# A change to a kernel

A Trainium2 kernel in raw Bass. Each change is traced through the code before it is run; then its result is given, and at the end why.

## The inputs

From the reference program:

~~~python
kernel_name = 'mk_audio_tower_d2_tok_audfeat256_r4_098c61'
~~~

The reference program's inputs, by name, type and shape:

~~~text
x: float32 [32, 375, 64]
L0_tok_w: float32 [5, 1, 64]
L0_tok_b: float32 [64]
L0_tok_gamma: float32 [64]
L0_tok_beta: float32 [64]
L0_tok_alpha: float32 [64]
L0_attn_Wq: float32 [64, 256]
L0_attn_Wk: float32 [64, 256]
L0_attn_Wv: float32 [64, 256]
L0_attn_Wo: float32 [256, 64]
L0_attn_bo: float32 [64]
L0_ffn_hl_w: float32 [4, 16, 64]
L0_ffn_hl_b: float32 [4, 16]
L0_ffn_wq: float32 [4, 4, 16, 16]
L0_ffn_wk: float32 [4, 16, 16]
L0_ffn_wv: float32 [4, 16, 16]
L0_ffn_gate_w: float32 [4, 4, 64]
L0_ffn_gate_b: float32 [4, 4]
L0_ffn_ln_g: float32 [16]
L0_ffn_ln_b: float32 [16]
L0_ffn_fc1_w: float32 [16, 16]
L0_ffn_fc1_b: float32 [16]
L0_ffn_fc2_w: float32 [16, 16]
L0_ffn_fc2_b: float32 [16]
L0_ffn_fnorm_g: float32 [16]
L0_ffn_fnorm_b: float32 [16]
L0_ffn_fgate_w: float32 [4, 64]
L1_attn_Wqkv: float32 [192, 64]
L1_attn_bqkv: float32 [192]
L1_attn_Wproj: float32 [64, 64]
L1_attn_bproj: float32 [64]
L1_attn_temperature: float32 [1, 8, 1, 1]
L1_ffn_gamma: float32 [64]
L1_ffn_beta: float32 [64]
L1_ffn_Wr: float32 [64, 8]
L1_ffn_br: float32 [8]
L1_ffn_W1: float32 [8, 64, 128]
L1_ffn_b1: float32 [8, 128]
L1_ffn_W2: float32 [8, 128, 64]
L1_ffn_b2: float32 [8, 64]
~~~

## The kernel

This version passes the check below. Parts that the changes do not touch are left out, as marked.

~~~python
from contextlib import ExitStack
import numpy as np
import concourse.bass as bass
from concourse import mybir
F32 = mybir.dt.float32
BF16 = mybir.dt.bfloat16
U32 = mybir.dt.uint32
ALU = mybir.AluOpType
ACT = mybir.ActivationFunctionType
AX = mybir.AxisListType
B, T_IN, C = 32, 375, 64
TAPS, STRIDE = 5, 2
N = (T_IN + STRIDE - 1) // STRIDE
PAD = ((N - 1) * STRIDE + TAPS - T_IN) // 2
P = N // 2
HALVES = 2
# ... lines 17 to 24 left out
NH, NE, D = 4, 4, 16
TH, TD = 8, 8
E, HID = 8, 128
# ... lines 28 to 36 left out
for _name, _cols in [
# ... lines 38 to 42 left out
    ("gamma", C), ("beta", C), ("br", E), ("w1", E * HID), ("wr", E), ("b1", E), ("w2", E * C),
# ... lines 44 to 47 left out
def build(nc, x_t, tok_w, weights, out):
    with ExitStack() as ctx:
        def sb(name, shape, dt=F32):
            return ctx.enter_context(nc.sbuf_tensor(name, shape, dt))
        stream = sb("stream", [P, TILES, C])
        wsb = sb("wsb", [128, W_COLS])
        ident = sb("ident", [128, 128])
# ... lines 55 to 58 left out
        w_parts = sb("w_parts", [128, 3, E * (HID + 1)], BF16)
# ... lines 60 to 62 left out
        env = dict(nc=nc, stream=stream, w=w, ident=ident, identb=identb, ones=ones,
# ... lines 64 to 75 left out
def tokenizer(env, x_t, tok_w, weights, wsb):
    nc, stream, w_parts = env["nc"], env["stream"], env["w_parts"]
    ident, identb, ones, neg_half = env["ident"], env["identb"], env["ones"], env["neg_half"]
# ... lines 79 to 82 left out
    with ExitStack() as ctx:
        def sb(name, shape, dt=F32):
            return ctx.enter_context(nc.sbuf_tensor("tok_" + name, shape, dt))
# ... lines 86 to 89 left out
        par = sb("par", [128, TOK_COLS])
# ... lines 91 to 108 left out
        rest = sb("rest", [128, E * (HID + 1)])
# ... lines 110 to 118 left out
        turned, stored, parts_set = sem("turned"), sem("stored"), sem("parts_set")
# ... lines 120 to 133 left out
        def _(pool):
            nc.gpsimd.memset(block_mean[:], 1.0 / C).then_inc(const_set, 1)
            nc.gpsimd.memset(ident[:], 0.0).then_inc(const_set, 1)
# ... lines 137 to 140 left out
            for m, n in ((ident, 128), (identb, P)):
# ... lines 142 to 165 left out
            whole = wsb[:, start:start + E * (HID + 1)]
# ... lines 167 to 175 left out
        def _(pe):
# ... lines 177 to 186 left out
            def turn(c):
                pe.wait_ge(out_ready, c + 1)
                for k in range(BANKS):
                    need(pe, stored, BANKS * (c - 1) + k + 1)
                    for q in range(2):
                        for h in range(HALVES):
                            dst = TP[0:P, k, q * 256:(q + 1) * 256].rearrange("p (b h c) -> p b h c", b=2, h=HALVES)[:, :, h, :]
                            last = nc.tensor.transpose(dst, act_out[c % 2][:, 2 * k + q, h * P:(h + 1) * P], ident[:])
# ... lines 195 to 202 left out
        def _(act):
# ... lines 204 to 216 left out
            def store(c):
                for k in range(BANKS):
                    act.wait_ge(turned, BANKS * c + k + 1)
                    first_tile = (c * CP + 2 * k) * 2 * HALVES
                    nc.scalar.activation(stream[:, first_tile:first_tile + 8, :].rearrange("p t c -> p (t c)"),
                                         TP[0:P, k, :], ACT.Copy).then_inc(stored, 1)
# ... lines 223 to 316 left out
def need(eng, sem, value):
    if not (isinstance(value, int) and value <= 0):
        eng.wait_ge(sem, value)
def alibi_attention(env):
    nc, stream, w = env["nc"], env["stream"], env["w"]
    ident, neg_half, w_parts = env["ident"], env["neg_half"], env["w_parts"]
# ... lines 323 to 331 left out
    with ExitStack() as ctx:
        def sb(name, shape, dt=F32):
            return ctx.enter_context(nc.sbuf_tensor("al_" + name, shape, dt))
        def two(name, shape, dt=F32):
            return [sb(f"{name}{i}", shape, dt) for i in range(2)]
# ... lines 337 to 371 left out
        X = psum("X", [128, 512])
        names = """consts table_set stats_ready settled var_set rstd_ready xn_ready
            x_full out_used xT_used v_used k_used q_used kpad_ready r_full r_used shift_full shift_used t_full t_used
            causal_done o_full o_used dve_step""".split()
# ... lines 376 to 381 left out
        def valid(r):
            return not isinstance(r, int) or 0 <= r < B
# ... lines 384 to 405 left out
        def _(pool):
# ... lines 407 to 420 left out
            def constants():
# ... lines 422 to 438 left out
                const(nc.gpsimd.tensor_copy(eye[:], ident[:]))
# ... lines 440 to 492 left out
        def _(pe):
# ... lines 494 to 560 left out
            def project_qk(name, x):
                return [(X[:, g * N:(g + 1) * N], w(name, C)[:, g * 128:(g + 1) * 128], x[:, 0:N], True, True)
                        for g in range(U)]
            def body(t, par):
# ... lines 565 to 572 left out
                if valid(t - 5):
                    pe.wait_ge(sem["o_used"], U * (t - 5 + 1))
                    fill(t, "out", [(X[0:P, h * C:(h + 1) * C], onT[odd][:, g, h * P:(h + 1) * P],
# ... lines 576 to 579 left out
                if valid(t - 1):
                    pe.wait_ge(sem["xn_ready"], t)
                    fill(t, "xT", [(X[0:C, h * P:(h + 1) * P], xn[:, h, :], ident[0:P, 0:P], True, True)
# ... lines 583 to 585 left out
                if valid(t - 2):
                    pe.wait_ge(sem["xT_used"], t - 1)
                    fill(t, "v", [(X[:, s * 256:(s + 1) * 256], xT[par][:, QB * s:QB * s + 128], w("wv", C), True, True)
# ... lines 589 to 604 left out
        def _(act):
# ... lines 606 to 616 left out
            def body(t, par):
# ... lines 618 to 633 left out
                if valid(t - 1):
# ... lines 635 to 637 left out
                    nc.scalar.activation(xT[odd][:, 0:N], X[0:C, 0:N], ACT.Copy).then_inc(sem["xT_used"], 1)
                if valid(t - 2):
                    act.wait_ge(sem["x_full"], x_full(t, "v"))
                    need(act, sem["o_full"], U * (t - 3))
                    nc.scalar.activation(flat(v[par][:]), X[:, :], ACT.Copy).then_inc(sem["v_used"], 1)
# ... lines 643 to 646 left out
                if valid(t - 1):
                    act.wait_ge(sem["x_full"], x_full(t, "k"))
                    need(act, sem["t_full"], U * (t - 2))
                    nc.scalar.activation(kT[odd][:, :, 0:N], X[:, 0:U * N].rearrange("p (g n) -> p g n", g=U), ACT.Copy)\
# ... lines 651 to 653 left out
                if valid(t - 1):
                    act.wait_ge(sem["x_full"], x_full(t, "q"))
                    need(act, sem["r_full"], 4 * (t - 2))
                    for dst in (qTb[odd][:, :, 0:N], qT[odd][:]):
                        nc.scalar.activation(dst, X[:, 0:U * N].rearrange("p (g n) -> p g n", g=U), ACT.Copy,
# ... lines 659 to 661 left out
        def _(dve):
# ... lines 663 to 679 left out
            def maxima(r, g):
# ... lines 681 to 683 left out
                nc.vector.tensor_reduce(negmaxA[g][:, 0::32], R[:, 0, :].rearrange("p (n s) -> p n s", n=QUAD), AX.X, ALU.max,
                                        negate=True).then_inc(sem["r_used"], 1)
                dve.wait_ge(sem["r_full"], 2 * u + 2)
                nc.vector.tensor_reduce(negmaxB[g][:, 32:97:64], R[:, 1, 0:PAIRED * N].rearrange("p (j s) -> p j s", j=PAIRED),
                                        AX.X, ALU.max, negate=True).then_inc(sem["r_used"], 1)
# ... lines 689 to 696 left out
            def add_out(b):
                dve.wait_ge(sem["x_full"], x_full(b + 5, "out"))
                bo = w("bo", P).unsqueeze(1).broadcast_to([P, HALVES, C])
                steps.link(nc.vector.tensor_tensor(added[:], X[0:P, 0:HALVES * C].rearrange("p (h c) -> p h c", h=HALVES), bo,
# ... lines 701 to 726 left out
def expert_attention(env):
    nc, stream, w = env["nc"], env["stream"], env["w"]
    ident, identb, neg_half = env["ident"], env["identb"], env["neg_half"]
# ... lines 730 to 741 left out
    with ExitStack() as ctx:
        def sb(name, shape, dt=F32):
            return ctx.enter_context(nc.sbuf_tensor("ex_" + name, shape, dt))
        def two(name, shape, dt=F32):
            return [sb(f"{name}{i}", shape, dt) for i in range(2)]
# ... lines 747 to 779 left out
        mixed = sb("mixed", [P, HALVES, NE, NH, D])
# ... lines 781 to 797 left out
        X = psum("X", [128, 512])
        names = """consts stats_set settled aggregate stats_ready var_set rstd_ready xn_ready
            xT_full xT_used sx_full sx_used k_full k_used kb01_full kb01_used kb23_full kb23_used q01_full q01_used q23_full q23_used v_full v_used m_used
            pickA_full pickA_used pickB_full pickB_used znT_full znT_used fc1_full fc1_used fc2_full fc2_used fg_full
            fg_used r_full r_used tA_full tA_used tB_full tB_used causal_done o_full o_used gate_ready gexp_ready gs_ready mixed_ready
            z_centred sq_ready zvar_ready zrstd_ready zn_ready h1m_ready fgate_ready fexp_ready dve_step""".split()
# ... lines 804 to 807 left out
        def valid(r):
            return not isinstance(r, int) or 0 <= r < B
        def row_halves(r):
            return stream[:, bass.ds(r * HALVES, HALVES), :]
# ... lines 812 to 837 left out
        def _(pool):
# ... lines 839 to 849 left out
            const(nc.gpsimd.tensor_copy(eye[:], ident[:]))
# ... lines 851 to 877 left out
            def body(t, par):
                for e in range(NE):
                    r = t - TAIL - 1
                    if e == 0 and valid(r):
                        pool.wait_ge(sem["gs_ready"], r + 1)
                        for h in range(HALVES):
                            nc.gpsimd.tensor_tensor(mixed[:, h], outs[:, h],
# ... lines 885 to 908 left out
        def _(pe):
# ... lines 910 to 916 left out
            def by_halves(rows, cols, lhs, rhs):
                return [(X[0:rows, h * cols:(h + 1) * cols], lhs(h), rhs(h)) for h in range(HALVES)]
            def projections(which):
                return [(X[:, i * N:(i + 1) * N], ewqb[:, n * 128:(n + 1) * 128], sxb[:])
                        for i, n in enumerate(which)]
            def padded_keys(which):
                return [(X[:, i * N:(i + 1) * N], ewkb[:, n, :], sxb[:]) for i, n in enumerate(which)]
            def picks(par, cols):
                return [(X[0:P, i * PICK:(i + 1) * PICK], oT[par][:, i, cols], w("pick")[:, i * PICK:(i + 1) * PICK])
# ... lines 926 to 997 left out
            def body(t, par):
                rf, ru, rt, rm, rn, rl = t - FRONT, t - UNIT, t - TAIL, t - MLP, t - FIN, t - LAST
                odd = 1 - par
                for e in range(NE):
# ... lines 1002 to 1018 left out
                    if e == 0 and valid2(rm):
                        pe.wait_ge(sem["zn_ready"], rm + 1)
                        fill(t, "znT", by_halves(128, P, lambda h: zn[odd][:, h].rearrange("p a c -> p (a c)"),
                                                 lambda h: ident[0:P, 0:P]))
# ... lines 1023 to 1025 left out
                    if e == 3 and valid(rf):
                        fill(t, "k", [(X[:, 0:N], w("ewk"), sxT[odd][:, 0:N])])
                    if valid(fr):
                        max_scores(fr, fpar, fe)
                    if e == 0 and valid(rf):
                        pe.wait_ge(sem["xn_ready"], rf + 1)
                        fill(t, "xT", by_halves(C, P, lambda h: xn[:, h, :], lambda h: ident[0:P, 0:P]))
                    if e == 1 and valid(rf):
                        fill(t, "q01", projections((0, 1)))
                    if e == 2 and valid(rm):
                        pe.wait_ge(sem["znT_used"], rm + 1)
                        fill(t, "fc1", [(X[:, 0:N], w("fc1"), znT[odd][:])])
# ... lines 1038 to 1043 left out
                    if e == 0 and valid(rf):
                        pe.wait_ge(sem["xT_used"], rf + 1)
                        fill(t, "sx", [(X[:, 0:N], w("hl_t", C), xT[:])])
# ... lines 1047 to 1050 left out
                    if e == 3 and valid(rf):
                        fill(t, "v", [(X[:, 0:C], sxT[odd][:, 0:K0], w("ewv")),
                                      (X[:, C:2 * C], sxT[odd][:, QB:NP], w("ewv"))])
# ... lines 1054 to 1056 left out
        def _(act):
            def used(name, dst, rows, cols, func=ACT.Copy, **kw):
                src = X[rows, cols]
# ... lines 1060 to 1062 left out
            def body(t, par):
# ... lines 1064 to 1066 left out
                for e in range(NE):
# ... lines 1068 to 1114 left out
                    if e == 3 and valid(rt):
                        act.wait_ge(sem["gate_ready"], rt + 1)
                        nc.scalar.activation(gate_exp[:], gate[:], ACT.Exp).then_inc(sem["gexp_ready"], 1)
                    if e == 3 and valid(rf):
                        act.wait_ge(sem["v_full"], rf + 1)
                        for s, rows in enumerate((ALL, slice(QB, 128))):
                            nc.scalar.activation(vals[odd][rows, s, :, 0:D],
                                                 X[rows, s * C:(s + 1) * C].rearrange("p (n d) -> p n d", n=NH), ACT.Copy)\
# ... lines 1123 to 1126 left out
        def _(dve):
# ... lines 1128 to 1136 left out
            def maxima_early(r, e):
                u = r * NE + e
                dve.wait_ge(sem["r_full"], 2 * u + 1)
                red(negmaxA[e % 2][:, D::32], R[:, 0, :].rearrange("p (n s) -> p n s", n=NH), AX.X, ALU.max, negate=True)\
                    .then_inc(sem["r_used"], 1)
            def maxima_late(r, e):
                u = r * NE + e
                dve.wait_ge(sem["r_full"], 2 * u + 2)
                red(negmaxB[e % 2][:, 48:113:64], R[:, 1, 0:PAIRED * N].rearrange("p (j s) -> p j s", j=PAIRED), AX.X,
# ... lines 1146 to 1153 left out
            def pick_heads(r, h, name):
                dve.wait_ge(sem[name + "_full"], r + 1)
                pick = X[0:P, 0:NE * PICK].rearrange("p (e c) -> p e c", e=NE)
# ... lines 1157 to 1161 left out
            def body(t, par):
# ... lines 1163 to 1165 left out
                if valid(rn):
                    dve.wait_ge(sem["fc2_full"], rn + 1)
                    tt(hx[:], X[0:P, 0:HALVES * C].rearrange("p (h c) -> p h c", h=HALVES), over_halves("fc2_b"), ALU.add)\
                        .then_inc(sem["fc2_used"], 1)
                if valid(rg):
                    dve.wait_ge(sem["gexp_ready"], rg + 1)
                    flat = gate_exp[:].rearrange("p h n e -> p (h n) e")
                    link(red(top[:], flat, AX.X, ALU.add))
# ... lines 1174 to 1189 left out
                if valid(rz):
                    dve.wait_ge(sem["mixed_ready"], HALVES * (rz + 1))
                    for h in range(HALVES):
                        steps.mark(red(z[:, h, 0, :], mixed[:, h].rearrange("p e n d -> p (n d) e"), AX.X, ALU.add))
                if valid(rl):
                    dve.wait_ge(sem["fg_full"], rl + 1)
                    gates = X[0:P, 0:HALVES * NH].rearrange("p (h n) -> p h n", h=HALVES)
                    link(red(ftop[:], gates, AX.X, ALU.max))
# ... lines 1198 to 1213 left out
                if valid2(rz):
                    steps.settle()
                    link(red(zmean[:], groups(z), AX.X, ALU.add))
# ... lines 1217 to 1228 left out
                if valid(rl):
                    dve.wait_ge(sem["fexp_ready"], rl + 1)
                    link(red(fsum[:], fexp[:], AX.X, ALU.add))
# ... lines 1232 to 1235 left out
                if valid2(rz):
                    dve.wait_ge(sem["sq_ready"], rz + 1)
                    link(red(zvar[:], groups(sq), AX.X, ALU.add))
# ... lines 1239 to 1243 left out
                if valid(rl):
# ... lines 1245 to 1247 left out
                    steps.mark(tt(row_halves(rl), row_halves(rl), fout[:], ALU.add))
                if valid(rt):
# ... lines 1250 to 1252 left out
                    link(red(flat, glog[:].rearrange("p h e n f -> p h (n f) e"), AX.X, ALU.add))
                    link(tt(flat, flat, over_halves("gate_b"), ALU.add))
                    flat = gate[:].rearrange("p h n f -> p (h n) f")
                    link(red(top[:], flat, AX.X, ALU.max))
                    tt(flat, flat, top[:].unsqueeze(2).broadcast_to([P, HALVES * NH, NE]), ALU.subtract)\
                        .then_inc(sem["gate_ready"], 1)
# ... lines 1259 to 1274 left out
def residual_rows(env, residual):
    nc, stream, w, ident, neg_half = env["nc"], env["stream"], env["w"], env["ident"], env["neg_half"]
    with ExitStack() as ctx:
        def sb(name, shape, dt=F32):
            return ctx.enter_context(nc.sbuf_tensor("re_" + name, shape, dt))
# ... lines 1280 to 1288 left out
        stats_set, moments_ready, var_set, rstd_ready, xn_ready, xT_full, xT_ready, sx_full, stored = [
            ctx.enter_context(nc.semaphore("re_" + n)) for n in
            "stats_set moments_ready var_set rstd_ready xn_ready xT_full xT_ready sx_full stored".split()]
        ctx.callback(clear_semaphores, nc, [stats_set, moments_ready, var_set, rstd_ready, xn_ready, xT_full, xT_ready,
                                            sx_full, stored])
        block = ctx.enter_context(nc.Block())
        @block.vector
        def _(dve):
# ... lines 1297 to 1306 left out
            nc.vector.tensor_tensor(residual[:].rearrange("p h (n d) -> p n h d", n=NH),
                                    SX[0:P, 0:ROWS * D].rearrange("p (n h d) -> p n h d", n=NH, h=HALVES),
                                    w("hl_b", P).rearrange("p (n d) -> p n d", n=NH).unsqueeze(2)
                                    .broadcast_to([P, NH, HALVES, D]), ALU.add).then_inc(stored, 1)
# ... lines 1311 to 1319 left out
        def _(pe):
            for i in range(ROWS):
                pe.wait_ge(xn_ready, i + 1)
                last = nc.tensor.matmul(XT[0:C, i // 4, (i % 4) * P:(i % 4 + 1) * P], xn[:, i, :], ident[0:P, 0:P],
# ... lines 1324 to 1349 left out
def taylor_attention(env):
    nc, stream, w = env["nc"], env["stream"], env["w"]
    ident, ones = env["ident"], env["ones"]
# ... lines 1353 to 1359 left out
    with ExitStack() as ctx:
        def sb(name, shape, dt=F32):
            return ctx.enter_context(nc.sbuf_tensor("ta_" + name, shape, dt))
        def two(name, shape, dt=F32):
            return [sb(f"{name}{i}", shape, dt) for i in range(2)]
# ... lines 1365 to 1398 left out
        (consts, stats_set, var_set, moments_ready, std_ready, rstd_set, xn_ready, xT_full, xT_ready, qkv_full,
         qkv_ready, squares_ready, v1_ready, norm2_ready, norm_ready, factor_set, qkn_ready, qq_ready, kk_ready,
         qqT_full, qqT_ready, kv_full, kv_ready, y_full, rec_set, y_ready, yT_full, yT_ready, out_full,
         added_set, stored, settled) = [sem(n) for n in (
             "consts stats_set var_set moments_ready std_ready rstd_set xn_ready xT_full xT_ready qkv_full "
             "qkv_ready squares_ready v1_ready norm2_ready norm_ready factor_set qkn_ready qq_ready kk_ready "
             "qqT_full qqT_ready kv_full kv_ready y_full rec_set y_ready yT_full yT_ready out_full "
             "added_set stored settled").split()]
# ... lines 1407 to 1409 left out
        def valid(r):
            return not isinstance(r, int) or 0 <= r < B
        def row_halves(r):
            return stream[:, bass.ds(r * HALVES, HALVES), :]
# ... lines 1414 to 1460 left out
        def _(pe):
            def body(t, par):
                r = t - 7
                p = (par + 7) % 2
                if valid(r):
# ... lines 1466 to 1468 left out
                    for h in range(HALVES):
                        last = nc.tensor.transpose(OUT[0:C, h * P:(h + 1) * P], y[p][:, h].rearrange("p a b -> p (a b)"),
                                                   ident[0:P, 0:P])
# ... lines 1472 to 1474 left out
                if valid(r):
                    pe.wait_ge(qq_ready, HALVES * (r + 1))
                    need(pe, qqT_ready, 3 * r)
                    for c, (head, n) in enumerate(CHUNKS):
                        for h in range(HALVES):
                            last = nc.tensor.transpose((QQ0, QQ1)[c // 2][0:n * F, (c % 2) * N + h * P:(c % 2) * N + h * P + P],
                                                       qq[p][:, h, head:head + n].rearrange("p a d i -> p (a d i)"),
                                                       ident[0:P, 0:P])
                        if c in (1, CH - 1):
                            last.then_inc(qqT_full, 1)
                    for h in range(HALVES):
                        last = nc.tensor.transpose(QT[0:C, h * P:(h + 1) * P], qkn[p][:, h, 0:C], ident[0:P, 0:P])
# ... lines 1487 to 1502 left out
                if valid(r):
# ... lines 1504 to 1514 left out
                    last.then_inc(y_full, 1)
# ... lines 1516 to 1534 left out
                if valid(r):
# ... lines 1536 to 1538 left out
                    for h in range(HALVES):
                        last = nc.tensor.transpose(XT[0:C, h * P:(h + 1) * P], xn[p][:, h, :], ident[0:P, 0:P])
# ... lines 1541 to 1544 left out
        def _(act):
            def body(t, par):
# ... lines 1547 to 1559 left out
                if valid(r):
                    need(act, y_full, r - 1)
# ... lines 1562 to 1570 left out
                if valid(r):
                    need(act, y_full, r - 1)
# ... lines 1573 to 1586 left out
        def _(dve):
            def body(t, par):
# ... lines 1589 to 1610 left out
                if valid(r):
                    dve.wait_ge(squares_ready, r + 1)
                    nc.vector.tensor_reduce(norm2[p][:], squares[p][:].rearrange("p h (a d) -> p (h a) d", d=TD), AX.X,
# ... lines 1614 to 1624 left out
                    dve.wait_ge(factor_set, 3 * r + 3)
                    parts = qkv[p][:, :, 0:128].rearrange("p h (a d) -> p h a d", d=TD)
                    for dst, n in ((ext[p][:, :, :, 0:TD], TD), (ext[p][:, :, :, TD:EXT], EXT - TD),
                                   (qkn[p][:, :, 0:2 * C].rearrange("p h (a d) -> p h a d", d=TD), TD)):
                        nc.vector.tensor_tensor(dst, parts[:, :, :, 0:n],
                                                factor[:].rearrange("p (h a) -> p h a", h=HALVES).unsqueeze(3)
                                                .broadcast_to([P, HALVES, 2 * TH, n]), ALU.mult).then_inc(qkn_ready, 1)
                    dve.wait_ge(qkn_ready, 3 * (r + 1))
                    for h in range(HALVES):
                        nc.vector.tensor_tensor(qq[p][:, h], *factors(ext[p], h, 0), ALU.mult)\
                            .then_inc(qq_ready, 1)
                r, p = t - 5, (par + 5) % 2
                if valid(r):
                    dve.wait_ge(kv_full, r + 1)
                    for head, rows, n in ((0, HC * F, TH // HC * HC), (TH // HC * HC, TH % HC * F, TH % HC)):
                        m = mask2[0:rows, 0:min(n, HC)].rearrange("p a b -> p (a b)")
                        nc.vector.tensor_tensor(
                            kv2[p][0:rows, head:head + n].rearrange("p (c a) b -> p c (a b)", a=min(n, HC)),
                            KV[0:rows, head * V1:(head + n) * V1].rearrange("p (c a) -> p c a", a=min(n, HC) * V1),
                            m.unsqueeze(1).broadcast_to([rows, max(1, n // HC), min(n, HC) * V1]), ALU.mult)\
                            .then_inc(kv_ready, 1)
                    nc.vector.tensor_tensor(kv1[p][:], KV[0:C + 1, 128:128 + TH * V1].rearrange("p (a b) -> p a b", a=TH),
                                            mask1[:], ALU.mult).then_inc(kv_ready, 1)
                r, p = t - 6, (par + 6) % 2
                if valid(r):
                    dve.wait_ge(y_full, r + 1)
                    Yv = Y[0:P, 0:HALVES * TH * V1].rearrange("p (a b c) -> p a b c", a=HALVES, b=TH)
                    nc.vector.reciprocal(rec[:], Yv[:, :, :, TD]).then_inc(rec_set, 1)
                    dve.wait_ge(rec_set, r + 1)
                    nc.vector.tensor_tensor(y[p][:], Yv[:, :, :, 0:TD], rec[:].unsqueeze(3).broadcast_to([P, HALVES, TH, TD]),
                                            ALU.mult).then_inc(y_ready, 1)
                r, p = t - 2, par
                if valid(r):
                    dve.wait_ge(qkv_full, r + 1)
                    need(dve, v1_ready, r - 1)
                    nc.vector.tensor_tensor(qkv[p][:], QKV[0:P, 0:HALVES * 192].rearrange("p (h c) -> p h c", h=HALVES),
                                            w("bqkv", P).unsqueeze(1).broadcast_to([P, HALVES, 192]), ALU.add)\
                        .then_inc(qkv_ready, 1)
                r, p = t - 7, (par + 7) % 2
                if valid(r):
                    dve.wait_ge(out_full, r + 1)
                    need(dve, stored, r)
                    nc.vector.tensor_tensor(added[:], OUT[0:P, 256:256 + HALVES * C].rearrange("p (h c) -> p h c", h=HALVES),
                                            w("bproj", P).unsqueeze(1).broadcast_to([P, HALVES, C]), ALU.add)\
                        .then_inc(added_set, 1)
                r = t - 7
                if valid(r):
                    dve.wait_ge(added_set, r + 1)
                    nc.vector.tensor_tensor(row_halves(r), row_halves(r), added[:], ALU.add).then_inc(stored, 1)
            dve.wait_ge(consts, CONSTS)
            skewed_loop(dve, body, DEPTH)
def mixture(env, out):
    nc, stream, w = env["nc"], env["stream"], env["w"]
    ident, identb, neg_half, w_parts = env["ident"], env["identb"], env["neg_half"], env["w_parts"]
    PAIRS = ((0, 0), (0, 1), (1, 2))
    with ExitStack() as ctx:
        def sb(name, shape, dt=F32):
            return ctx.enter_context(nc.sbuf_tensor("mo_" + name, shape, dt))
        def two(name, shape, dt=F32):
            return [sb(f"{name}{i}", shape, dt) for i in range(2)]
        def psum(name, dt=F32):
            return ctx.enter_context(nc.psum_tensor("mo_" + name, [128, 2048 // mybir.dt.size(dt)], dt))
        stats = sb("stats", [P, HALVES, 6])
        moments = [sb(f"moments{i}", [P, HALVES, 2]) for i in range(2)]
        var = two("var", [P, HALVES])
        rstd = two("rstd", [P, HALVES])
        xn = sb("xn", [P, HALVES, C])
        xg = two("xg", [P, HALVES, C])
        xs = two("xs", [P, HALVES, 4, C], BF16)
        rest = two("rest", [P, HALVES, C])
        xT = two("xT", [128, 2, N], BF16)
        hT = two("hT", [HID, E, N])
        logits = sb("logits", [P, HALVES, E])
        best = two("best", [P, HALVES, E])
        which = sb("which", [P, HALVES, E], U32)
        whichf = two("whichf", [P, HALVES, 2])
        behind = two("behind", [P, HALVES])
        half_tanh = two("half_tanh", [P, HALVES])
        share = sb("share", [P, HALVES, 2])
        number = sb("number", [P, E])
# ... lines 1705 to 1721 stand in the diff
        GROUP = 4
        block = ctx.enter_context(nc.Block())
        def valid(r):
            return not isinstance(r, int) or 0 <= r < B
        def row_halves(r):
            return stream[:, bass.ds(r * HALVES, HALVES), :]
        def over_halves(name):
            return w(name, P).unsqueeze(1).broadcast_to([P, HALVES, w(name, P).shape[1]])
        @block.sync
        def _(sp):
            o = out.rearrange("b (h p) c -> h p b c", h=HALVES)
            for first in range(0, B, GROUP):
                sp.wait_ge(b2_used, first + GROUP)
                for h in range(HALVES):
                    tiles = slice(first * HALVES + h, (first + GROUP) * HALVES, HALVES)
                    sp.dma_start(o[h][:, first:first + GROUP, :], stream[:, tiles, :]).then_inc(written, 16)
            sp.wait_ge(written, 16 * HALVES * (B // GROUP))
        @block.gpsimd
        def _(pool):
            nc.gpsimd.iota(number[:], pattern=[[1, E]], base=0, channel_multiplier=0,
                           allow_small_or_imprecise_dtypes=True).then_inc(consts, 1)
            def body(t, par):
                r, p = t - 1, 1 - par
                if valid(r):
                    pool.wait_ge(var_ready, r + 1)
                    need(pool, xn_set, 2 * (r - 1))
                    nc.gpsimd.tensor_tensor(rstd[p][:], var[p][:], neg_half[0:P, 0:HALVES], ALU.pow)\
                        .then_inc(rstd_ready, 1)
                r, p = t - 3, 1 - par
                if valid(r):
                    pool.wait_ge(xg_ready, r + 1)
                    need(pool, xT_full, r - 1)
                    pool.sem_inc(fence, 1)
                    nc.gpsimd.tensor_copy(xs[p][:, :, 0], xg[p][:]).then_inc(parts_ready, 1)
                    nc.gpsimd.tensor_copy(xs[p][:, :, 2], xg[p][:]).then_inc(parts_ready, 1)
                    pool.wait_ge(parts_ready, 5 * r + 2)
                    nc.gpsimd.tensor_tensor(rest[p][:], xg[p][:], xs[p][:, :, 0], ALU.subtract).then_inc(parts_ready, 1)
                    pool.wait_ge(parts_ready, 5 * r + 3)
                    pool.sem_inc(fence, 1)
                    nc.gpsimd.tensor_copy(xs[p][:, :, 1], rest[p][:]).then_inc(parts_ready, 1)
                    pool.wait_ge(parts_ready, 5 * r + 4)
                    nc.gpsimd.tensor_tensor(xs[p][:, :, 3], rest[p][:], xs[p][:, :, 1], ALU.subtract)\
                        .then_inc(parts_ready, 1)
            skewed_loop(pool, body, DEPTH)
        @block.tensor
        def _(pe):
            def body(t, par):
                r, p = t - 6, par
                if valid(r):
                    for h in range(HALVES):
                        pe.wait_ge(h_ready, E * (r + 1))
                        need(pe, y_used, HALVES * r)
                        for e in range(E):
                            last = nc.tensor.matmul(YB[h][0:P, e * C:(e + 1) * C], hT[p][:, e, h * P:(h + 1) * P],
                                                    w("w2")[:, e * C:(e + 1) * C], start=True, stop=True)
                        last.then_inc(y_full, 1)
                r, p = t - 8, par
                if valid(r):
                    pe.wait_ge(gateT_ready, r + 1)
                    need(pe, b2_used, r)
# ... lines 1782 to 1787 stand in the diff
                    pe.wait_ge(xT_ready, r + 1)
                    need(pe, logits_set, r)
                    for h in range(HALVES):
                        for n, (a, b) in enumerate(PAIRS):
                            last = nc.tensor.matmul(LG[0:P, h * E:(h + 1) * E], xT[p][:, a, h * P:(h + 1) * P],
                                                    w_parts[:, b, E * HID:E * HID + E], start=(n == 0), stop=(n == 2))
                    last.then_inc(logits_full, 1)
                    for e in range(E):
                        if e % 2 == 0:
                            need(pe, h_ready, E * r + e - 2)
                        for n, (a, b) in enumerate(PAIRS):
                            last = nc.tensor.matmul(HB[e // 2 % 2][:, (e % 2) * N:(e % 2 + 1) * N],
                                                    w_parts[:, b, e * HID:(e + 1) * HID], xT[p][:, a, :],
                                                    start=(n == 0), stop=(n == 2))
                        if e % 2:
                            last.then_inc(h_full, 1)
                r, p = t - 7, 1 - par
                if valid(r):
                    pe.wait_ge(gate_ready, r + 1)
                    need(pe, gateT_ready, r)
                    for h in range(HALVES):
                        last = nc.tensor.matmul(GT[0:E, h * P:(h + 1) * P], gate[p][:, h, :], ident[0:P, 0:P],
                                                start=True, stop=True)
                    last.then_inc(gateT_full, 1)
                r, p = t - 3, 1 - par
                if valid(r):
                    pe.wait_ge(parts_ready, 5 * (r + 1))
                    need(pe, xT_ready, r)
                    for k in range(2):
                        for h in range(HALVES):
                            last = nc.tensor.transpose(XT[:, k * N + h * P:k * N + (h + 1) * P],
                                                       xs[p][:, h, 2 * k:2 * k + 2, :].rearrange("p a c -> p (a c)"),
                                                       identb[:])
                    last.then_inc(xT_full, 1)
            skewed_loop(pe, body, DEPTH)
        @block.scalar
        def _(act):
            def body(t, par):
                r, p = t - 5, 1 - par
                if valid(r):
                    act.wait_ge(behind_ready, r + 1)
                    need(act, share_set, r - 1)
                    nc.scalar.activation(half_tanh[p][:], behind[p][:], ACT.Tanh, scale=0.5).then_inc(tanh_ready, 1)
                r, p = t - 4, par
                if valid(r):
                    need(act, y_full, HALVES * (r - 1))
                    for e in range(E):
                        if e % 2 == 0:
                            act.wait_ge(h_full, E // 2 * r + e // 2 + 1)
                        nc.scalar.activation(hT[p][:, e, :], HB[e // 2 % 2][:, (e % 2) * N:(e % 2 + 1) * N], ACT.Gelu,
                                             bias=w("b1")[:, e:e + 1]).then_inc(h_ready, 1)
                r, p = t - 7, 1 - par
                if valid(r):
                    act.wait_ge(gateT_full, r + 1)
                    need(act, b2_full, r - 1)
                    nc.scalar.activation(gateT[p][:], GT[0:E, 0:N], ACT.Copy).then_inc(gateT_ready, 1)
                r, p = t - 3, 1 - par
                if valid(r):
                    act.wait_ge(xT_full, r + 1)
                    need(act, h_full, E // 2 * (r - 1))
                    nc.scalar.activation(xT[p][:].rearrange("p a n -> p (a n)"), XT[:, 0:2 * N], ACT.Copy)\
                        .then_inc(xT_ready, 1)
            skewed_loop(act, body, DEPTH)
        @block.vector
        def _(dve):
            def body(t, par):
                r, p = t - 6, par
                if valid(r):
                    dve.wait_ge(tanh_ready, r + 1)
                    for k, sign in ((0, -0.5), (1, 0.5)):
                        last = nc.vector.tensor_scalar(share[:, :, k], half_tanh[p][:], sign, 0.5, ALU.mult, ALU.add)
                    last.then_inc(share_set, 1)
                    dve.wait_ge(share_set, r + 1)
                    for k in range(2):
                        for h in range(HALVES):
                            last = nc.vector.tensor_scalar(pick[:, k, h, :], number[:], whichf[p][:, h, k:k + 1],
                                                           share[:, h, k:k + 1], ALU.is_equal, ALU.mult)
                    last.then_inc(pick_set, 1)
                    dve.wait_ge(pick_set, r + 1)
                    need(dve, gateT_full, r - 1)
                    nc.vector.tensor_tensor(gate[p][:], pick[:, 0], pick[:, 1], ALU.add).then_inc(gate_ready, 1)
                r, p = t - 5, 1 - par
                if valid(r):
                    dve.wait_ge(logits_full, r + 1)
                    nc.vector.tensor_tensor(logits[:], LG[0:P, 0:HALVES * E].rearrange("p (h e) -> p h e", h=HALVES),
                                            over_halves("br"), ALU.add).then_inc(logits_set, 1)
                    dve.wait_ge(logits_set, r + 1)
                    dve.sem_inc(stats_settled, 1)
                    for h in range(HALVES):
                        last = nc.vector.max(best[p][:, h, :], logits[:, h, :])
                    last.then_inc(best_set, 1)
                    dve.wait_ge(best_set, 2 * r + 1)
                    need(dve, tanh_ready, r - 1)
                    nc.vector.tensor_tensor(behind[p][:], best[p][:, :, 1], best[p][:, :, 0], ALU.subtract)\
                        .then_inc(behind_ready, 1)
                    for h in range(HALVES):
                        last = nc.vector.max_index(which[:, h, :], best[p][:, h, :], logits[:, h, :])
                    last.then_inc(best_set, 1)
                    dve.wait_ge(best_set, 2 * r + 2)
                    nc.vector.tensor_copy(whichf[p][:], which[:, :, 0:2]).then_inc(whichf_ready, 1)
                r, p = t - 6, par
                if valid(r):
# ... lines 1890 to 1912 stand in the diff
                    for h in range(HALVES):
                        last = nc.vector.tensor_scalar(xn[:, h, :], stream[:, r * HALVES + h, :], moments[p][:, h, 0:1],
                                                       rstd[p][:, h:h + 1], ALU.subtract, ALU.mult)
                    last.then_inc(xn_set, 1)
                    dve.wait_ge(xn_set, 2 * r + 1)
                    nc.vector.tensor_tensor(xn[:], xn[:], over_halves("gamma"), ALU.mult).then_inc(xn_set, 1)
                    dve.wait_ge(xn_set, 2 * r + 2)
                    need(dve, parts_ready, 5 * (r - 1))
                    nc.vector.tensor_tensor(xg[p][:], xn[:], over_halves("beta"), ALU.add).then_inc(xg_ready, 1)
                r, p = t, par
                if valid(r):
                    for h in range(HALVES):
                        last = nc.vector.bn_stats(stats[:, h, :], stream[:, r * HALVES + h, :])
                    last.then_inc(stats_set, 1)
                    dve.wait_ge(stats_set, r + 1)
                    dve.sem_inc(stats_settled, 1)
                    for h in range(HALVES):
                        last = nc.vector.bn_aggr(moments[p][:, h, :], stats[:, h, :])
                    last.then_inc(moments_ready, 1)
                    dve.wait_ge(moments_ready, r + 1)
                    need(dve, rstd_ready, r - 1)
                    nc.vector.tensor_scalar(var[p][:], moments[p][:, :, 1], 1.0 + LN_EPS, LN_EPS * LN_EPS, ALU.mult,
                                            ALU.add).then_inc(var_ready, 1)
            dve.wait_ge(consts, 1)
            skewed_loop(dve, body, DEPTH)
def lay_out(a):
    big = np.zeros((128, W_COLS), np.float32)
    def at(name):
        s, n = WEIGHTS[name]
        return big[:, s:s + n]
    def rows(name, v):
        at(name)[:, :] = np.broadcast_to(np.reshape(v, (1, -1)), (128, v.size))
    for dst, src in (("wq", "Wq"), ("wk", "Wk"), ("wv", "Wv")):
        at(dst)[0:C] = a["L0_attn_" + src]
    for g in range(2):
        at("wo")[:, g * C:(g + 1) * C] = a["L0_attn_Wo"][g * 128:(g + 1) * 128]
    rows("bo", a["L0_attn_bo"])
    at("hl_bt")[:, 0] = 1.0
    for n in range(NH):
        r, c = slice(32 * n, 32 * n + D), slice(D * n, D * n + D)
        at("hl_t")[0:C, r] = a["L0_ffn_hl_w"][n].T
        at("hl_bt")[r, 0] = a["L0_ffn_hl_b"][n]
        at("hl")[0:C, c] = a["L0_ffn_hl_w"][n].T
        at("ewk")[r, r] = a["L0_ffn_wk"][n].T
        at("ewv")[r, c] = a["L0_ffn_wv"][n].T
        at("fc1")[c, c] = a["L0_ffn_fc1_w"].T
        at("fc2")[c, c] = a["L0_ffn_fc2_w"].T
        at("fc1_b")[c, 0] = a["L0_ffn_fc1_b"]
        for e in range(NE):
            at("ewq")[r, 128 * e + 32 * n:128 * e + 32 * n + D] = a["L0_ffn_wq"][n, e].T
            pick = at("pick")[:, 84 * e:84 * (e + 1)]
            pick[r, c] = np.eye(D, dtype=np.float32)
            pick[32 * n + D, C + n] = 1.0
            pick[r, 68 + 4 * n:72 + 4 * n] = a["L0_ffn_gate_w"][n, :, e * D:(e + 1) * D].T
    rows("hl_b", a["L0_ffn_hl_b"])
    rows("gate_b", a["L0_ffn_gate_b"])
    rows("fc2_b", np.tile(a["L0_ffn_fc2_b"], NH))
    for dst in ("g", "b"):
        rows("norm_" + dst, np.concatenate([np.tile(a["L0_ffn_" + src + dst], NH) for src in ("ln_", "fnorm_")]))
    at("fgate")[C:2 * C] = np.reshape(a["L0_ffn_fgate_w"], (NH, C)).T
    at("wproj")[0:C, 0:C] = a["L1_attn_Wproj"].T
    at("wqkv")[0:C] = a["L1_attn_Wqkv"].T
    rows("bqkv", a["L1_attn_bqkv"])
    rows("bproj", a["L1_attn_bproj"])
    rows("temp", a["L1_attn_temperature"])
    rows("gamma", a["L1_ffn_gamma"])
    rows("beta", a["L1_ffn_beta"])
    for half in (slice(0, C), slice(C, 2 * C)):
        at("wr")[half] = a["L1_ffn_Wr"]
    rows("br", a["L1_ffn_br"])
    for e in range(E):
        for half in (slice(0, C), slice(C, 2 * C)):
            at("w1")[half, e * HID:(e + 1) * HID] = a["L1_ffn_W1"][e]
        at("b1")[:, e] = a["L1_ffn_b1"][e]
        at("w2")[:, e * C:(e + 1) * C] = a["L1_ffn_W2"][e]
    at("b2")[0:E] = a["L1_ffn_b2"]
    return big
def lay_out_tokens(a):
    padded = np.zeros((B, STRIDE * PHASE, C), np.float32)
    padded[:, PAD:PAD + T_IN] = a["x"]
# ... lines 1993 to 2010 left out
~~~

## The check

Each version is built for the chip and then run in the instruction-level simulator with its race detector on. The run must end, and the outputs must be finite and agree with the reference within bounds. A version can fail by a data race, a semaphore race, a deadlock, NaN or inf, wrong values, a read of memory that it has not written, or a refusal by the build. The simulator fills memory that was never written with NaN and refuses most reads of bytes that still belong to an earlier tile.

## Change 1, to the kernel above

~~~diff
--- before.py
+++ after.py
@@ -1705,17 +1705,16 @@
         pick = sb("pick", [P, 2, HALVES, E])
         gate = two("gate", [P, HALVES, E])
         gateT = two("gateT", [E, N])
-        weighted = sb("weighted", [P, HALVES, E, C])
-        mixed = sb("mixed", [P, HALVES, C])
+        weighted = two("weighted", [P, HALVES, E, C])
         XT = psum("XT", BF16)
         LG, GT, B2, H0, H1, Y0, Y1 = [psum(n) for n in "LG GT B2 H0 H1 Y0 Y1".split()]
         HB, YB = (H0, H1), (Y0, Y1)
         names = ("consts stats_set stats_settled moments_ready var_ready rstd_ready xn_set xg_ready xT_full xT_ready "
                  "h_full h_ready logits_full logits_set best_set behind_ready tanh_ready whichf_ready share_set "
-                 "pick_set gate_ready y_full y_used mixed_set gateT_full gateT_ready b2_full b2_used stored parts_ready fence").split()
+                 "pick_set gate_ready y_full y_used sum_used gateT_full gateT_ready b2_full b2_used stored parts_ready fence").split()
         (consts, stats_set, stats_settled, moments_ready, var_ready, rstd_ready, xn_set, xg_ready, xT_full, xT_ready,
          h_full, h_ready, logits_full, logits_set, best_set, behind_ready, tanh_ready, whichf_ready, share_set,
-         pick_set, gate_ready, y_full, y_used, mixed_set, gateT_full, gateT_ready, b2_full,
+         pick_set, gate_ready, y_full, y_used, sum_used, gateT_full, gateT_ready, b2_full,
          b2_used, stored, parts_ready, fence) = [ctx.enter_context(nc.semaphore("mo_" + n)) for n in names]
         written = ctx.enter_context(nc.semaphore("mo_written"))
         DEPTH = 8
@@ -1782,6 +1781,15 @@
                     for h in range(HALVES):
                         last = nc.tensor.matmul(B2[0:P, h * C:(h + 1) * C], gateT[p][:, h * P:(h + 1) * P],
                                                 w("b2", E), start=True, stop=True)
+                r, p = t - 7, 1 - par
+                if valid(r):
+                    pe.wait_ge(y_used, HALVES * (r + 1))
+                    need(pe, sum_used, r)
+                    for h in range(HALVES):
+                        for e in range(E):
+                            last = nc.tensor.matmul(B2[0:P, (HALVES + h) * C:(HALVES + h + 1) * C], ident[0:P, 0:P],
+                                                    weighted[p][:, h, e, :], start=(e == 0), stop=(e == E - 1))
+                if valid(t - 7) or valid(t - 8):
                     last.then_inc(b2_full, 1)
                 r, p = t - 4, par
                 if valid(r):
@@ -1890,23 +1898,23 @@
                     dve.wait_ge(gate_ready, r + 1)
                     for h in range(HALVES):
                         dve.wait_ge(y_full, HALVES * r + h + 1)
-                        nc.vector.tensor_tensor(weighted[:, h], YB[h][0:P, :].rearrange("p (e c) -> p e c", e=E),
+                        if valid(r - 2):
+                            dve.wait_ge(b2_full, r - 1)
+                        nc.vector.tensor_tensor(weighted[p][:, h], YB[h][0:P, :].rearrange("p (e c) -> p e c", e=E),
                                                 gate[p][:, h, :].unsqueeze(2).broadcast_to([P, E, C]), ALU.mult)\
                             .then_inc(y_used, 1)
                 r, p = t - 8, par
                 if valid(r):
-                    dve.wait_ge(b2_full, r + 1)
+                    dve.wait_ge(b2_full, r + 2)
                     nc.vector.tensor_tensor(row_halves(r), row_halves(r),
                                             B2[0:P, 0:HALVES * C].rearrange("p (h c) -> p h c", h=HALVES),
                                             ALU.add).then_inc(b2_used, 1)
-                r, p = t - 6, par
-                if valid(r):
-                    dve.wait_ge(y_used, HALVES * (r + 1))
-                    for h in range(HALVES):
-                        last = nc.vector.tensor_reduce(mixed[:, h, :], weighted[:, h].rearrange("p e c -> p c e"), AX.X, ALU.add)
-                    last.then_inc(mixed_set, 1)
-                    dve.wait_ge(mixed_set, r + 1)
-                    nc.vector.tensor_tensor(row_halves(r), row_halves(r), mixed[:], ALU.add).then_inc(stored, 1)
+                r, p = t - 7, 1 - par
+                if valid(r):
+                    dve.wait_ge(b2_full, r + 1)
+                    nc.vector.tensor_tensor(row_halves(r), row_halves(r),
+                                            B2[0:P, HALVES * C:2 * HALVES * C].rearrange("p (h c) -> p h c", h=HALVES),
+                                            ALU.add).then_inc(sum_used, 1)
                 r, p = t - 2, par
                 if valid(r):
                     dve.wait_ge(rstd_ready, r + 1)
~~~

### Trace

1. The diff, hunk by hunk.
- Allocation: `weighted` becomes two SBUF slots and `mixed` goes. Semaphore `mixed_set` becomes `sum_used` in both lists, at the same position. `stored` stays in the lists.
- PE: after the `b2` matmuls of row t-8, identity matmuls sum `weighted[p]` of row t-7 into B2 columns 128:256. One `b2_full` increment per body now covers both.
- DVE, row t-6: a `b2_full >= r - 1` wait is added and the write goes to `weighted[p]`.
- DVE, row t-8: the wait becomes `b2_full >= r + 2`.
- DVE, row t-6 reduce and `mixed` add: removed. In their place a row t-7 add reads B2 columns 128:256 and increments `sum_used`.

2. Space and shapes. A `weighted` slot takes 2*8*64*4 = 4096 bytes per partition. The second slot, less 512 for `mixed`, adds 3584 bytes. Other SBUF sizes are left out, so no total can be formed. PSUM still has eight tensors of one bank. The sum writes columns 128:256 of B2's 512 fp32, in pieces of [P, 64]. Stationary `ident[0:P, 0:P]` and moving `weighted[p][:, h, e, :]` are fp32 SBUF operands on P = 94 partitions. The DVE add has one PSUM input and one SBUF input. These are legal.

3. Slots. DVE writes row r in body r+6 with `p = par`, which is slot r%2. PE reads it in body r+7 with `1 - par`, again r%2. Row 0 is written at t=6 and read at t=7 after `pe.wait_ge(y_used, HALVES * (r + 1))` = 2. The slots agree, and written data precedes the first read.

4. `b2_full` counts. PE increments at t=7 (value 1), t=8 (2), a middle t=20 (14) and t=38 (32, for rows 30 and 31). The last is t=39 (33, row 31 of `b2` alone). So body t leaves t-6. DVE row t-8 waits r+2 = t-6 and row t-7 waits r+1 = t-6, both met by PE body t. At t=39, 33 is reached. No wait exceeds the final count.

5. Reuse of `weighted[p]`. DVE row t-6 overwrites row t-8, which PE summed in body t-1, leaving `b2_full` = t-7. The added wait asks r-1 = t-7. At t=8 this is 1, from PE body 7. That line orders the overwrite.

6. Does the shifted count weaken another waiter? ACT row t-7 has `need(act, b2_full, r - 1)` before overwriting `gateT[p]`, last read for row t-9 in PE body t-1. The wait asks t-8, now met after body t-2, one body too early. However `act.wait_ge(gateT_full, r + 1)` asks t-6, which PE posts in body t, after that read in its queue. The Trainium skill's TensorE page says MATMULs start and complete in program order, so this reader is covered.

7. Could there be a cycle? PE body t waits on `y_used` 2(t-6), `b2_used` t-8 and `sum_used` t-7, all produced by DVE body t-1. It also waits on `gateT_ready` t-7 from ACT body t-1. DVE body t waits on PE body t, whose sum sits before its later blocks. No wait reaches forward in a loop.

8. Accumulation groups. For each h, eight matmuls run with `start=(e == 0)` and nothing else opens a group in B2 between them. A later start clears bits, not data, and each earlier group is finished. The partial results survive.

9. Do the PE writes to B2 wait for every DVE reader of that bank? In body t-1, DVE runs first the row t-9 add (`b2_used` becomes t-8), then the row t-8 add, reading `B2[0:P, HALVES * C:2 * HALVES * C]` (`sum_used` becomes t-7). In body t, PE's first B2 writes, to columns 0:128, follow only `pe.wait_ge(gateT_ready, r + 1)` and `need(pe, b2_used, r)`, with r = t-8. `need(pe, sum_used, r)` comes after those matmuls have been issued.

Take t=20: PE waits `b2_used >= 12`, posted by DVE's row 11 add in body 19. DVE then still has its row 12 add to do, reading B2 columns 128:256. PE may start the `b2` matmuls of row 12 during that read.

Does an earlier PE wait cover it? `y_used >= 28` comes from row 13 weighting, before both adds in DVE body 19. `h_ready` and `gateT_ready` come from ACT on rows whose inputs predate those adds. Nothing orders the pair. The columns are disjoint, but bank and partitions are the same, and the skill's PSUM page makes a TensorE write with a VectorE read in one bank and quadrant a collision whatever the columns. This is a fault.

10. Order of the two adds into `stream`. Row r gets the sum add in body r+7 and the `b2` add in body r+8, which reads what the first wrote. In steady state, DVE self-waits such as `xn_set` and `share_set` on later instructions lie between. For row 30, the body 38 wait `b2_full >= 32` needs PE's `sum_used >= 31`, which is the row 30 sum add.

Row 31: the sum add is DVE's final instruction of t=38. At t=39 only row t-8 = 31 is valid, with `b2_full >= 33`. PE body 39 skips the sum block (t-7 = 32), so of DVE's counts it waits only for `b2_used >= 31`, posted by the row 30 add before the row 31 sum add. So 33 can arrive with `sum_used` = 32 still pending. DVE then reads row 31 of `stream` with no wait on its writer. The skill's VectorE page warns that DRAIN does not make a same-engine read-after-write safe. This is a second unordered pair, on the same bytes.

In the version before, the row 31 `mixed` add (t=37) preceded the row 30 `b2` add (t=38), whose `b2_used` = 31 gated the final PE group. The move removed that cover.

11. Removed waits. `dve.wait_ge(y_used, ...)` and `dve.wait_ge(mixed_set, ...)` guarded only the deleted reduce and add. No line of `mixture` waits on its `stored`. The output DMA waits `b2_used`, posted by the later add of each row, so it is not moved ahead of the sum add.

12. Weighing. Counts, slots, shapes and values are consistent, and no hang follows. The bank B2 conflict recurs from body 8 on: PE writes columns 0:128 while DVE may read 128:256. The row 31 `stream` read-after-write comes at the tail. Both are missing orderings, which a race detector should report whatever the values. The bank pair is met first; if disjoint columns escape, the tail pair remains. The forecast is a data race.

Verdict before the run: it fails with a data race (chance of passing: 5 in 100).

### Result

The version failed with a data race.

~~~text
PsumBankConflict: PSUM bank conflict (core 0): PE WRITE(mo_B2) and the earlier DVE READ(mo_B2) both use PSUM bank 3, partitions 0-31, and nothing orders them: the earlier instruction is DVE instruction #3238 and engine PE is only synchronized with DVE instructions through #3237.
Prior Instruction I-10624 : DVE TensorTensor wait:S[mo_b2_full]>=1 out=[dt.float32@stream_set:[[4096, 94], [1, 128]]] in=[dt.float32@stream_set:[[4096, 94], [1, 128]], dt.float32@mo_B2_set+128:[[512, 94], [1, 128]]] op=AluOpType.add  update:S[mo_sum_used]++1
Current Instruction I-9298 :  PE Matmult wait:S[mo_gateT_ready]>=1 out=[dt.float32@mo_B2_set:[[512, 94], [1, 64]]] in=[dt.float32@wsb_set+4998:[[5062, 8], [1, 64]], dt.float32@mo_gateT0_set:[[188, 8], [1, 94]]] start_tensor_calc=True stop_tensor_calc=True tile_size=(32, 128) tile_position=(0, 0) 
~~~

## Trying a fix

Step 9 found this: `mo_sum_used` posted by DVE #3238, which waits `mo_b2_full` >= 1 (row 0, body 7), is unawaited by the body 8 `b2` matmul at `mo_gateT_ready` >= 1. Waiting for `r + 1` before that matmul cures this and step 10's tail pair.

~~~diff
--- before.py
+++ after.py
@@ -1779,4 +1779,5 @@
                     pe.wait_ge(gateT_ready, r + 1)
                     need(pe, b2_used, r)
+                    pe.wait_ge(sum_used, r + 1)
                     for h in range(HALVES):
                         last = nc.tensor.matmul(B2[0:P, h * C:(h + 1) * C], gateT[p][:, h * P:(h + 1) * P],
~~~

In body t the `b2` block now waits `sum_used >= t - 7`, posted by DVE body t-1, so both B2 readers finish before either PE write. At t=39 it asks 32, the final count, and the resulting `b2_full` = 33 carries the row 31 `stream` write to its reader. The sum block already waited for this count where both rows are valid, so no cycle appears. A fault hidden behind the first remains the risk. Chance of passing: 90 in 100.

The patched version passed the check.

The pass confirms that with `pe.wait_ge(sum_used, r + 1)` the check finds no unordered pair; the patched version was not run on a chip. It is a cure by real ordering. It gives up only the overlap of a body's `b2` matmuls with the previous body's sum add. The later `need(pe, sum_used, r)` asks the same count and now adds nothing. The tail pair's fault was never shown by a run of its own.

## Why change 1 failed

The deciding rule is in the Trainium skill's PSUM page: a TensorE write and a VectorE access to one bank and quadrant must be ordered, even at disjoint columns. Before the change the `b2` add was B2's only reader, so `need(pe, b2_used, r)` was enough.

A chip would be exposed too: that page reports PSUM_COLLISION and wrong read data when the accesses overlap in time. Whether they overlap in a given run is timing.

The trace in hindsight. The trace's forecast was right. Step 9 decided it: `b2_used` >= t-8 stops at the row t-9 add and leaves the row t-8 sum add uncovered.

The result settles step 12's doubt whether disjoint columns escape: they do not.

Step 10's second fault, row 31 of `stream` at t=39, holds by the code, but no run reported it. The patched version lacks it: PE body 39 now waits `sum_used` >= 32, so `b2_full` = 33 follows the sum add. Step 2 left the SBUF total open because lines were left out; the pass shows that it fits.

To carry over. When a change adds a region with its own reader to an occupied PSUM bank on the same quadrants, check that each TensorE write there is ordered, by its own wait or through others, with the reads of either region, whatever the columns.
